# A change to a kernel

A Trainium2 kernel in Tile for eight cores. Each change is traced through the code before it is run; then its result is given, and at the end why.

## The inputs

From the reference program:

~~~python
kernel_name = 'mk_recurrent_d2_jaxref_r8_8caf19'
~~~

The reference program's inputs, by name, type and shape, before any split over the cores:

~~~text
L0_attn_x: bfloat16 [16, 256, 128]
L0_attn_W_w: bfloat16 [384, 128]
L0_attn_W_b: bfloat16 [384]
L0_attn_proj_w: bfloat16 [128, 128]
L0_attn_proj_b: bfloat16 [128]
L0_attn_ln_g: bfloat16 [128]
L0_attn_ln_b: bfloat16 [128]
L0_attn_rpb: bfloat16 [511, 16]
L0_ffn_gate_W: bfloat16 [128, 8]
L0_ffn_gate_b: bfloat16 [8]
L0_ffn_W1: bfloat16 [8, 128, 512]
L0_ffn_b1: bfloat16 [8, 512]
L0_ffn_W2: bfloat16 [8, 512, 128]
L0_ffn_b2: bfloat16 [8, 128]
L1_attn_W_Q: bfloat16 [128, 128]
L1_attn_W_K: bfloat16 [128, 128]
L1_attn_W_V: bfloat16 [128, 128]
L1_ffn_Wr: bfloat16 [128, 8]
L1_ffn_rb: bfloat16 [8]
L1_ffn_W1: bfloat16 [8, 128, 256]
L1_ffn_W2: bfloat16 [8, 256, 128]
L1_ffn_W3: bfloat16 [8, 128, 256]
L1_ffn_Ws1: bfloat16 [128, 256]
L1_ffn_Ws2: bfloat16 [256, 128]
L1_ffn_Ws3: bfloat16 [128, 256]
~~~

## The kernel

This version passes the check below. Parts that the changes do not touch are left out, as marked.

~~~python
import numpy as np
import ml_dtypes
from contextlib import ExitStack
import concourse.bass as bass
import concourse.tile as tile
from concourse import mybir
F32 = mybir.dt.float32
F16 = mybir.dt.float16
BF = mybir.dt.bfloat16
AF = mybir.ActivationFunctionType
ALU = mybir.AluOpType
AX = mybir.AxisListType
PERM = np.arange(256).reshape(128, 2).T.reshape(256)
def input_shard_spec():
    return {"L0_attn_x": (("core_a", "core_b", "hbm"), None, None)}
def _constants():
    p = np.arange(128)
    ident = np.eye(128, dtype=np.float32)
    flip = np.eye(128, dtype=np.float32)[::-1].copy()
    upper = (p[:, None] <= p[None, :]).astype(np.float32)
    cb1 = np.concatenate([ident, flip, upper], axis=1).astype(ml_dtypes.bfloat16)
    n = PERM.astype(np.float64)
    decay = 0.9 ** np.abs(n[:, None] - n[None, :])
    decay = decay.reshape(2, 128, 256).transpose(1, 0, 2).reshape(128, 512).astype(ml_dtypes.bfloat16)
    d = 128
    scale_vec = (np.arange(0, d, 2, dtype=np.float64) + 0.4 * d) / (1.4 * d)
    power = np.arange(256, dtype=np.float64) / 512.0
    scale = scale_vec[None, :] ** power[:, None]
    inv_freq = 1.0 / 10000.0 ** (np.arange(64, dtype=np.float64) / 64)
    sinus = np.arange(256, dtype=np.float64)[:, None] * inv_freq[None, :]
    rep = lambda a: np.repeat(a, 2, axis=-1).T[:, PERM]
    tabs = [np.cos(sinus) * scale, np.sin(sinus) * scale, np.cos(sinus) / scale, np.sin(sinus) / scale]
    tabs = np.concatenate([rep(a) for a in tabs], axis=1).astype(np.float16)
    iota = (np.arange(1024) + 1.0).astype(np.float16).reshape(1, 1024)
    masks = np.stack([((p % 32) // 8 == m) for m in range(4)], axis=1)
    prior = np.broadcast_to(np.arange(8, 0, -1), (128, 8))
    eoff = np.broadcast_to(128 * np.arange(8), (128, 8))
    scol = p[:, None] + 1 + 128 * np.arange(8)[None, :]
    cf = np.concatenate([masks, prior, eoff, scol], axis=1).astype(np.float32)
    blk = (np.arange(1024)[None, :] // 128 == np.arange(8)[:, None]).astype(ml_dtypes.bfloat16)
    return cb1, decay, tabs, iota, cf, blk
def kernel(tc, ins, outs):
    nc = tc.nc
    out = outs[0]
    ins = {k: v[tuple(slice(None) for _ in v.shape)] for k, v in ins.items()}
    consts = [nc.inline_tensor(a, name=n) for a, n in zip(_constants(), ("c_b", "c_decay", "c_tabs", "c_iota", "c_f", "c_blk"))]
    cb_d, decay_d, tabs_d, iota_d, cf_d, blk_d = consts
    with ExitStack() as st:
        st.enter_context(nc.allow_non_contiguous_dma(reason="small parameter loads"))
        st.enter_context(nc.allow_low_precision(reason="bf16 activations"))
        wp = st.enter_context(tc.tile_pool(name="weights", bufs=1))
        sp = st.enter_context(tc.tile_pool(name="work", bufs=2))
        dp = st.enter_context(tc.tile_pool(name="dram", bufs=1, space=bass.MemoryType.DRAM))
        pbig = st.enter_context(tc.tile_pool(name="pbig", bufs=2, space=bass.MemoryType.PSUM))
        pps = st.enter_context(tc.tile_pool(name="pps", bufs=4, space=bass.MemoryType.PSUM))
        def big():
            return pbig.tile([128, 1024], F32, name="big", tag="big")
        def ps(dt=F32):
            return pps.tile([128, 512 if dt == F32 else 1024], dt, name="ps", tag="ps")
        V, S, G, T = nc.vector, nc.scalar, nc.gpsimd, nc.tensor
# ... lines 61 to 64 left out
        xs = [wp.tile([128, 2, 128], BF, name=f"xs{b}") for b in range(2)]
        cb = wp.tile([128, 384], BF, name="cb")
        ident, flip, upper = cb[:, 0:128], cb[:, 128:256], cb[:, 256:384]
        ww = wp.tile([128, 3, 128], BF, name="ww")
        rp = wp.tile([128, 2, 16], BF, name="rp")
        cf = wp.tile([128, 28], F32, name="cf")
        hm, prior, eoff, scol = cf[:, 0:4], cf[:, 4:12], cf[:, 12:20], cf[:, 20:28]
        wb3 = wp.tile([128, 3], BF, name="wb3")
        gw = wp.tile([128, 8], BF, name="gw")
        iot = wp.tile([128, 1024], F16, name="iot")
        pw = wp.tile([128, 128], BF, name="pw")
        rowp = wp.tile([128, 128], BF, name="rowp")
        blk = wp.tile([128, 1024], BF, name="blk")
        b1 = wp.tile([128, 512], BF, name="b1")
        w1 = wp.tile([128, 8, 512], BF, name="w1")
        w2 = wp.tile([128, 8, 4, 128], BF, name="w2")
        b2 = wp.tile([128, 1024], BF, name="b2")
        wq = wp.tile([128, 128], BF, name="wq")
        wk = wp.tile([128, 128], BF, name="wk")
        wv = wp.tile([128, 128], BF, name="wv")
        wr = wp.tile([128, 8], BF, name="wr")
        tabs = wp.tile([128, 1024], F16, name="tabs")
        dec = wp.tile([128, 512], BF, name="dec")
        m1 = wp.tile([128, 9, 256], BF, name="m1")
        m3 = wp.tile([128, 9, 256], BF, name="m3")
        m2 = wp.tile([128, 9, 2, 128], BF, name="m2")
        EB = wp.tile([128, 16, 256], BF, name="EB")
        erd = dp.tile([16, 384], BF, name="erd")
        ER = wp.tile([16, 384], BF, name="ER")
        qtab, ktab = tabs[:, 0:512], tabs[:, 512:1024]
        decay = dec[:].rearrange("p (a k) -> p a k", a=2)
        EBv = EB[:].rearrange("p (jj a mm b) q -> p jj a mm b q", jj=2, a=2, mm=2)
        def bcast_load(q, name, src, n):
            t = wp.tile([128, n], BF, name=name)
            q(out=t[:], in_=src.rearrange("(o d) -> o d", o=1).broadcast_to([128, n]))
            return t
        MS = tc.manual_schedule
        ET = mybir.EngineType
        with MS(engines={ET.SP}):
            ld(out=xs[0][:], in_=x_d[0].rearrange("(p i) d -> p i d", i=2))
            ld(out=xs[1][:], in_=x_d[1].rearrange("(p i) d -> p i d", i=2))
# ... lines 106 to 112 left out
        with MS(engines={ET.SP}):
# ... lines 114 to 116 left out
        ones = wp.tile([128, 128], BF, name="ones")
        V.memset(ones[:], 1.0)
        fl = wp.tile([128, 69], BF, name="fl")
        nhalf = wp.tile([128, 4], F32, name="nhalf")
        G.memset(nhalf[:], -0.5)
        def stats(srcs, tag):
            n = len(srcs)
            st6 = sp.tile([128, n, 6], F32, name="st6", tag=tag + "6")
            mv = sp.tile([128, n, 2], F32, name="mv", tag=tag + "mv")
            rs = sp.tile([128, n], F32, name="rs", tag=tag + "rs")
            for i in range(n):
                V.bn_stats(out=st6[:, i, :], in_=srcs[i])
            for i in range(n):
                V.bn_aggr(out=mv[:, i, :], in_=st6[:, i, :])
            ve = sp.tile([128, n], F32, name="ve", tag=tag + "ve")
            V.tensor_scalar_add(out=ve[:], in0=mv[:, :, 1], scalar1=1e-5)
            G.tensor_tensor(out=rs[:], in0=ve[:], in1=nhalf[:, 0:n], op=ALU.pow)
            return mv, rs
        def normalise(dsts, srcs, mv, rs):
            for i, (dst, src) in enumerate(zip(dsts, srcs)):
                V.tensor_scalar(out=dst, in0=src, scalar1=mv[:, i, 0:1], scalar2=rs[:, i : i + 1], op0=ALU.subtract, op1=ALU.mult)
        two = lambda t: [t[:, i, :] for i in range(2)]
        def evac(eng, dst, src):
            if eng == "v":
                V.tensor_copy(out=dst, in_=src)
            else:
                S.copy(out=dst, in_=src)
        def trans(dst, srcs, eng="v", perm=None):
            p = ps(BF)
            n = len(srcs)
            for i, s in enumerate(srcs):
                T.transpose(p[:, i * 128 : (i + 1) * 128], s, ident if perm is None else perm)
            evac(eng, dst, p[:, 0 : n * 128])
        def trans_nat(dst, srcs, eng, perm=None):
            p = ps(BF)
            for i, s in enumerate(srcs):
                T.transpose(p[:, i * 128 : (i + 1) * 128], s, ident if perm is None else perm)
            evac(eng, dst.rearrange("d (p i) -> d i p", i=2), p[:, 0:256].rearrange("d (i p) -> d i p", i=2))
        bc3 = lambda t, n: t.rearrange("p (o e) -> p o e", o=1).broadcast_to([128, n, 8])
        bl3 = lambda t, n: t.rearrange("p (i o) -> p i o", o=1).broadcast_to([128, n, 8])
        def first_max(lv, n, dst, tag):
            mx = sp.tile([128, n], F32, name="mx", tag=tag + "mx")
            V.reduce_max(out=mx[:], in_=lv, axis=AX.X)
            eq = sp.tile([128, n, 8], F32, name="eq", tag=tag + "eq")
            V.tensor_tensor(out=eq[:], in0=lv, in1=bl3(mx[:], n), op=ALU.is_equal)
            V.tensor_mul(out=eq[:], in0=eq[:], in1=bc3(prior, n))
            pm = sp.tile([128, n], F32, name="pm", tag=tag + "pm")
            V.reduce_max(out=pm[:], in_=eq[:], axis=AX.X)
            V.tensor_tensor(out=dst, in0=eq[:], in1=bl3(pm[:], n), op=ALU.is_equal)
        start_order = MS(engines={ET.DVE, ET.Activation, ET.Pool, ET.PE})
        start_order.__enter__()
        isq = float(1.0 / np.sqrt(128.0))
        G.memset(ER[:, 0:128], 0.0)
        G.memset(fl[:, 68:69], 1.0)
        vs = [wp.tile([128, 2, 16, 9], BF, name=f"vs{b}") for b in range(2)]
        xT = [wp.tile([128, 256], BF, name=f"xT{b}") for b in range(2)]
        xn = [wp.tile([128, 2, 128], BF, name=f"xn{b}") for b in range(2)]
        xnT = [wp.tile([128, 256], BF, name=f"xnT{b}") for b in range(2)]
        xnR = [wp.tile([128, 256], BF, name=f"xnR{b}") for b in range(2)]
        qT = [wp.tile([128, 256], BF, name=f"qT{b}") for b in range(2)]
        km = [[wp.tile([128, 256], BF, name=f"km{m}_{b}") for m in range(4)] for b in range(2)]
        h0 = wp.tile([128, 4, 1024], BF, name="h0")
        scr = wp.tile([128, 1], F32, name="scr")
        S.activation(out=scr[:], in_=ones[:, 0:1], func=AF.Exp)
# ... lines 181 to 193 left out
        gc = wp.tile([128, 8], F32, name="gc")
        V.scalar_tensor_tensor(out=gc[:], in0=gps[:, 0:8], scalar=-1.0 / 128, in1=gw[:], op0=ALU.mult, op1=ALU.add)
        wbf = wp.tile([128, 3], F32, name="wbf")
        V.tensor_copy(out=wbf[:], in_=wb3[:])
        gh = wp.tile([128, 2, 8], BF, name="gh")
        V.tensor_copy(out=gh[:, 0, :], in_=gc[:])
        normalise(two(xn[0]), two(xs[0]), mv0[0], rs0[0])
        V.tensor_sub(out=gh[:, 1, :], in0=gc[:], in1=gh[:, 0, :])
        normalise(two(xn[1]), two(xs[1]), mv0[1], rs0[1])
        kbm = wp.tile([128, 4], F32, name="kbm")
        V.tensor_scalar_mul(out=kbm[:], in0=hm, scalar1=wbf[:, 1:2])
        wT = wp.tile([128, 384], BF, name="wT")
# ... lines 206 to 210 left out
        for i in range(4):
            for k in range(2):
                T.matmul(lps[:, i * 8 : i * 8 + 8], lhsT=xT[i // 2][:, (i % 2) * 128 : (i % 2) * 128 + 128], rhs=gh[:, k, :], start=(k == 0), stop=(k == 1))
        def keys_queries(b, engines):
            p = ps()
            T.matmul(p[:, 0:256], lhsT=wT[:, 0:128], rhs=xnT[b][:], start=True, stop=True)
            T.matmul(p[:, 256:512], lhsT=wT[:, 128:256], rhs=xnR[b][:], start=True, stop=True)
            ops = [lambda e: (S.activation(out=qT[b][:], in_=p[:, 0:256], func=AF.Identity, bias=wbf[:, 0:1]) if e == "s" else V.tensor_scalar_add(out=qT[b][:], in0=p[:, 0:256], scalar1=wbf[:, 0:1]))]
            for m in range(4):
                def op(e, m=m):
                    if e == "s":
                        S.activation(out=km[b][m][:], in_=p[:, 256:512], func=AF.Identity, bias=kbm[:, m : m + 1], scale=hm[:, m : m + 1])
                    else:
                        V.tensor_scalar(out=km[b][m][:], in0=p[:, 256:512], scalar1=wbf[:, 1:2], scalar2=hm[:, m : m + 1], op0=ALU.add, op1=ALU.mult)
                ops.append(op)
            for e, op in zip(engines, ops):
                op(e)
        def values(b, eng):
            p = ps()
            for i in range(2):
                T.matmul(p[:, i * 128 : (i + 1) * 128], lhsT=xnR[b][:, i * 128 : (i + 1) * 128], rhs=wT[:, 256:384], start=True, stop=True)
            evac(eng, vs[b][:, :, :, 0:8], p[:, 0:256].rearrange("p (i h d) -> p i h d", i=2, h=16))
        keys_queries(0, "sssss")
        lg = wp.tile([128, 4, 8], F32, name="lg")
        for i in range(4):
            V.scalar_tensor_tensor(out=lg[:, i, :], in0=lps[:, i * 8 : i * 8 + 8], scalar=rs0[i // 2][:, i % 2 : i % 2 + 1], in1=gb[:], op0=ALU.mult, op1=ALU.add)
        mk = wp.tile([128, 4, 8], BF, name="mk")
# ... lines 238 to 241 left out
        rmx = wp.tile([16, 2], F32, name="rmx")
        V.reduce_max(out=rmx[:, 0:1], in_=rps[0:16, 0:256], axis=AX.X)
        pe2 = wp.tile([128, 2, 4, 8], F32, name="pe2")
        V.tensor_mul(out=pe2[:, 1], in0=mk[:], in1=bc3(eoff, 4))
        ch = wp.tile([16, 1], F32, name="ch")
        V.tensor_scalar(out=ch[:], in0=rmx[:, 0:1], scalar1=rps[0:16, 0:1], scalar2=-0.5, op0=ALU.add, op1=ALU.mult)
# ... lines 248 to 251 left out
        S.activation(out=ER[:, 128:384], in_=rps[0:16, 0:256], func=AF.Exp, bias=ch[:], scale=1.0)
        def scores0(b, t):
# ... lines 254 to 272 left out
            e = sp.tile([128, 1024], BF, name="e", tag="e", bufs=12)
# ... lines 274 to 276 left out
            EBT[b].append((ev, eb))
        def mask0(b, t):
            ev, eb = EBT[b][t]
            (G if t in POOL_T[b] else V).tensor_mul(out=ev, in0=ev, in1=eb)
        POOL_T = ((0, 1), (0, 2))
        EBT = [[], []]
# ... lines 283 to 285 left out
        V.tensor_mul(out=pe2[:, 0], in0=cps[:, 0:32].rearrange("p (i e) -> p i e", i=4), in1=mk[:])
        po = wp.tile([128, 2, 4], F32, name="po")
        V.reduce_sum(out=po[:], in_=pe2[:], axis=AX.X)
        slot = wp.tile([128, 4], F32, name="slot")
        V.tensor_add(out=slot[:], in0=po[:, 0, :], in1=po[:, 1, :])
# ... lines 291 to 293 left out
        for i in range(4):
            t = wp.tile([128, 1024], BF, name=f"Pd{i}")
            V.tensor_scalar(out=t[:], in0=iot[:], scalar1=slot[:, i : i + 1], scalar2=None, op0=ALU.is_equal)
            Pd.append(t)
        V.tensor_reduce(out=rmx[:, 1:2], in_=rps[0:16, 0:256], axis=AX.X, op=ALU.min)
        with MS(engines={ET.SP}):
# ... lines 300 to 330 left out
        xe = [wp.tile([128, 512], BF, name=f"xe{hf}") for hf in range(2)]
# ... lines 332 to 338 left out
        pob = wp.tile([128, 2, 4], BF, name="pob")
        V.tensor_copy(out=pob[:], in_=po[:])
        V.tensor_scalar(out=fl[:, 64:68], in0=po[:, 0, :], scalar1=128.5, scalar2=None, op0=ALU.is_lt)
        w1v = w1[:].rearrange("p e (q c) -> p e c q", c=4)
        def experts_in(hf, c2):
            hs = slice(hf * 512, hf * 512 + 512)
            hp = big()
# ... lines 346 to 360 left out
        projT = wp.tile([128, 128], BF, name="projT")
        trans(projT[:], [pw[:]], "v")
        lng2 = wp.tile([128, 128], BF, name="lng2")
        lnb2 = wp.tile([128, 128], BF, name="lnb2")
        G.tensor_scalar_mul(out=lng2[:], in0=lng[:], scalar1=0.5)
        G.tensor_scalar_mul(out=lnb2[:], in0=lnb[:], scalar1=0.5)
        brow = wp.tile([128, 128], BF, name="brow")
        bps = ps()
        T.matmul(bps[:, 0:128], lhsT=wb3[:, 2:3].broadcast_to([128, 128]), rhs=projT[:], start=True, stop=True)
        V.tensor_add(out=brow[:], in0=bps[:, 0:128], in1=rowp[:])
        bc = lambda t: t[:].rearrange("p (o d) -> p o d", o=1).broadcast_to([128, 2, 128])
        def project0(xn_, on, gates, dst):
            ga, gx = gates
            y = ps()
            oT = sp.tile([128, 256], BF, name="oT", tag="oT")
            trans(oT[:], [on[:, i, :] for i in range(2)], "v")
            for i in range(2):
                sl = slice(i * 128, i * 128 + 128)
                T.matmul(y[:, sl], lhsT=ident, rhs=xn_[:, i, :], start=True, stop=False)
                T.matmul(y[:, sl], lhsT=ident, rhs=brow[:], start=False, stop=False)
                T.matmul(y[:, sl], lhsT=oT[:].rearrange("d (p i) -> d i p", i=2)[:, i, :], rhs=projT[:], start=False, stop=True)
            yv = y[:, 0:256].rearrange("p (i d) -> p i d", i=2)
            mv, rs = stats(two(yv), "sy")
            yc = sp.tile([128, 2, 128], F32, name="yc", tag="yc")
            for i in range(2):
                V.scalar_tensor_tensor(out=yc[:, i, :], in0=yv[:, i, :], scalar=mv[:, i, 0:1], in1=ga[:, i, :], op0=ALU.subtract, op1=ALU.mult)
            for i in range(2):
                V.scalar_tensor_tensor(out=dst[:, i, :], in0=yc[:, i, :], scalar=rs[:, i : i + 1], in1=gx[:, i, :], op0=ALU.mult, op1=ALU.add)
        def attention0(b):
            o_ps = pps.tile([128, 2, 16, 9], F32, name="o_ps", tag="ps")
            for h in range(16):
                j, m = h // 4, h % 4
                e0 = E0[b][(j // 2) * 2 + m // 2]
                o0 = (j % 2) * 512 + (m % 2) * 256
                e1 = E0[b][4 + j // 2]
                o1 = (j % 2) * 512 + m * 128
                T.matmul(o_ps[:, 0, h, :], lhsT=e0[:, o0 : o0 + 128], rhs=vs[b][:, 1, h, :], start=True, stop=True)
                T.matmul(o_ps[:, 1, h, :], lhsT=e0[:, o0 + 128 : o0 + 256], rhs=vs[b][:, 1, h, :], start=True, stop=False)
                T.matmul(o_ps[:, 1, h, :], lhsT=e1[:, o1 : o1 + 128], rhs=vs[b][:, 0, h, :], start=False, stop=True)
            rc = sp.tile([128, 2, 16], F32, name="rc", tag="rc")
            V.reciprocal(out=rc[:], in_=o_ps[:, :, :, 8])
            on = sp.tile([128, 2, 128], BF, name="on", tag="on")
            for i in range(2):
                V.tensor_mul(out=on[:, i, :].rearrange("p (h d) -> p h d", h=16), in0=o_ps[:, i, :, 0:8], in1=rc[:, i, :].rearrange("p (h o) -> p h o", o=1).broadcast_to([128, 16, 8]))
            cl = sp.tile([128, 2, 16], F32, name="cl", tag="cl")
            V.tensor_scalar(out=cl[:], in0=o_ps[:, :, :, 8], scalar1=1e-17, scalar2=1e35, op0=ALU.max, op1=ALU.min)
            V.tensor_tensor(out=fl[:, 32 * b : 32 * b + 32].rearrange("p (i h) -> p i h", i=2), in0=cl[:], in1=o_ps[:, :, :, 8], op=ALU.is_equal)
            return on
        def gate(fo_ap, xs_):
            th = sp.tile([128, 256], BF, name="th", tag="th")
            S.activation(out=th[:], in_=fo_ap, func=AF.Tanh, scale=0.5)
            g2 = sp.tile([128, 2, 128], BF, name="g2", tag="g2")
            V.scalar_tensor_tensor(out=g2[:].rearrange("p i d -> p (i d)"), in0=th[:], scalar=1.0, in1=fo_ap, op0=ALU.add, op1=ALU.mult)
            ga = sp.tile([128, 2, 128], BF, name="ga", tag="ga")
            V.tensor_mul(out=ga[:], in0=g2[:], in1=bc(lng2))
            V.tensor_mul(out=g2[:], in0=g2[:], in1=bc(lnb2))
            gx = sp.tile([128, 2, 128], F32, name="gx", tag="gx")
            V.tensor_add(out=gx[:], in0=g2[:], in1=xs_)
            return ga, gx
        x1 = [wp.tile([128, 2, 128], F32, name=f"x1_{b}") for b in range(2)]
        PT = wp.tile([128, 8, 512], BF, name="PT")
        ye = [wp.tile([128, 512], BF, name=f"ye{hf}") for hf in range(2)]
        slb = ps()
        for i in range(4):
            for k in range(2):
                T.matmul(slb[:, i * 128 : i * 128 + 128], lhsT=pob[:, k, i : i + 1].broadcast_to([128, 128]), rhs=ident, start=(k == 0), stop=(k == 1))
        sl16 = wp.tile([128, 512], F16, name="sl16")
        evac("v", sl16[:], slb[:])
        for e in range(8):
            V.tensor_scalar(out=PT[:, e, :], in0=sl16[:], scalar1=scol[:, e : e + 1], scalar2=None, op0=ALU.is_equal)
        def experts_mid(hf):
            yp = ps()
            for e4 in range(4):
                e = hf * 4 + e4
                for c in range(4):
                    T.matmul(yp[:, e4 * 128 : e4 * 128 + 128], lhsT=h0[:, c, e * 128 : e * 128 + 128], rhs=w2[:, e, c, :], start=(c == 0), stop=(c == 3))
            V.tensor_add(out=ye[hf][:], in0=yp[:], in1=b2[:, hf * 512 : hf * 512 + 512])
        def experts_out(b, fo):
            for i in range(2 * b, 2 * b + 2):
                for e in range(8):
                    T.matmul(fo[:, i * 128 : i * 128 + 128], lhsT=PT[:, e, i * 128 : i * 128 + 128], rhs=ye[e // 4][:, (e % 4) * 128 : (e % 4) * 128 + 128], start=(e == 0), stop=(e == 7))
            return gate(fo[:, b * 256 : b * 256 + 256], xs[b][:])
        experts_mid(0)
        for t in range(2):
# ... lines 445 to 452 left out
        gates = [experts_out(b, fo) for b in range(2)]
        project0(xn[0], on0[0], gates[0], x1[0])
        on0.append(attention0(1))
        project0(xn[1], on0[1], gates[1], x1[1])
        rg = wp.tile([16, 2], F32, name="rg")
        V.tensor_scalar_add(out=rg[:], in0=rmx[:], scalar1=ch[:])
        rg2 = wp.tile([16, 2], F32, name="rg2")
        V.tensor_scalar(out=rg2[:], in0=rg[:], scalar1=-80.0, scalar2=30.0, op0=ALU.max, op1=ALU.min)
        V.tensor_tensor(out=rg2[:], in0=rg2[:], in1=rg[:], op=ALU.is_equal)
        V.tensor_mul(out=fl[0:16, 68:69], in0=rg2[:, 0:1], in1=rg2[:, 1:2])
        fps = ps()
        T.matmul(fps[0:1, 0:69], lhsT=ones[:, 0:1], rhs=fl[:], start=True, stop=True)
        fsum = wp.tile([1, 1], F32, name="fsum")
        V.reduce_sum(out=fsum[:], in_=fps[0:1, 0:69], axis=AX.X)
        flag = wp.tile([1, 1], mybir.dt.int32, name="flag")
        V.tensor_scalar(out=flag[:], in0=fsum[:], scalar1=8831.5, scalar2=None, op0=ALU.is_lt)
        fv = nc.values_load(flag[0:1, 0:1], min_val=0, max_val=1)
        def scaled(w_ap, tokens, dst, eng):
            dg = sp.tile([128, 8, 128], BF, name="dg", tag="dg")
            G.affine_select(
                out=dg[:], in_=w_ap.rearrange("p (e o) -> p e o", o=1).broadcast_to([128, 8, 128]),
                compare_op=ALU.is_equal, fill=0.0, base=0, pattern=[[0, 8], [-1, 128]], channel_multiplier=1,
            )
            for hf in range(2):
                p = ps()
                T.matmul(p[:], lhsT=tokens, rhs=dg[:, hf * 4 : hf * 4 + 4, :], start=True, stop=True)
                evac("v" if hf == eng else "s", dst[:, hf * 4 : hf * 4 + 4, :], p[:].rearrange("p (e t) -> p e t", e=4))
        def fallback():
            un = lambda shape, dt, name: sp.tile(shape, dt, name=name, tag=name, bufs=1)
            xsu, xnu, mku = un([128, 512], BF, "xsu"), un([128, 512], BF, "xnu"), un([128, 32], BF, "mku")
            xnTu, xnRu, x1u = un([128, 512], BF, "xnTu"), un([128, 512], BF, "xnRu"), un([128, 512], F32, "x1u")
            for b in range(2):
                sl = slice(b * 256, b * 256 + 256)
                G.tensor_copy(out=xsu[:, sl], in_=xs[b][:].rearrange("p i d -> p (i d)"))
                G.tensor_copy(out=xnu[:, sl], in_=xn[b][:].rearrange("p i d -> p (i d)"))
                G.tensor_copy(out=xnTu[:, sl], in_=xnT[b][:])
                G.tensor_copy(out=xnRu[:, sl], in_=xnR[b][:])
            G.tensor_copy(out=mku[:], in_=mk[:].rearrange("p i e -> p (i e)"))
            with tc.For_i(0, 2) as bi:
# ... lines 492 to 509 left out
                for blkq in range(2):
# ... lines 511 to 513 left out
                    for j in range(4):
# ... lines 515 to 535 left out
                        for m in range(4):
                            for k in range(2):
                                T.matmul(op[:, m * 8 : m * 8 + 8], lhsT=pT[:, 2 * m + k, :], rhs=vn[:, k, (4 * j + m) * 8 : (4 * j + m) * 8 + 8], start=(k == 0), stop=(k == 1))
                        V.tensor_copy(out=on[:, 1 - blkq, 32 * j : 32 * j + 32], in_=op[:, 0:32])
                xm = sp.tile([128, 8, 256], BF, name="xm", tag="lo", bufs=1)
                mT = un([8, 256], BF, "mT")
                p = ps(BF)
                for i in range(2):
                    T.transpose(p[0:8, i * 128 : (i + 1) * 128], mkc[:, i * 8 : i * 8 + 8], ident)
                    scaled(mkc[:, i * 8 : i * 8 + 8], xnc[:, i * 128 : i * 128 + 128], xm[:, :, i * 128 : i * 128 + 128], i)
                V.tensor_copy(out=mT[:], in_=p[0:8, 0:256])
                h = un([128, 4, 256], BF, "hd")
                for c in range(4):
# ... lines 549 to 551 left out
                    T.matmul(hp[:, 0:256], lhsT=b1[0:8, :].rearrange("e (q c) -> e c q", c=4)[:, c, :], rhs=mT[:], start=False, stop=True)
                    S.activation(out=h[:, c, :], in_=hp[:, 0:256], func=AF.Gelu)
                fo = ps()
                for i in range(2):
                    pr = un([128, 8, 128], BF, "pr")
                    for hf in range(2):
# ... lines 558 to 561 left out
                        V.tensor_add(out=t[:], in0=yp[:], in1=b2[:, hf * 512 : hf * 512 + 512])
                        V.tensor_mul(out=pr[:, hf * 4 : hf * 4 + 4, :], in0=t[:].rearrange("p (e d) -> p e d", e=4), in1=mkc[:, i * 8 + hf * 4 : i * 8 + hf * 4 + 4].rearrange("p (e o) -> p e o", o=1).broadcast_to([128, 4, 128]))
                    for e in range(8):
                        T.matmul(fo[:, i * 128 : i * 128 + 128], lhsT=ident, rhs=pr[:, e, :], start=(e == 0), stop=(e == 7))
                gates = gate(fo[:, 0:256], xsc[:].rearrange("p (i d) -> p i d", i=2))
                x1c = un([128, 2, 128], F32, "x1c")
                project0(xnc[:].rearrange("p (i d) -> p i d", i=2), on, gates, x1c)
                V.tensor_copy(out=x1u[:, bass.ds(bi * 256, 256)], in_=x1c[:].rearrange("p i d -> p (i d)"))
            for b in range(2):
                V.tensor_copy(out=x1[b][:].rearrange("p i d -> p (i d)"), in_=x1u[:, b * 256 : b * 256 + 256])
        with tc.If(fv > 0):
            fallback()
        wrot = wp.tile([128, 2, 128], BF, name="wrot")
        for i, w in enumerate((wq, wk)):
            src = w[:].rearrange("p (h two) -> p h two", two=2)
            dst = wrot[:, i, :].rearrange("p (h two) -> p h two", two=2)
            G.tensor_scalar_mul(out=dst[:, :, 0], in0=src[:, :, 1], scalar1=-1.0)
            G.tensor_copy(out=dst[:, :, 1], in_=src[:, :, 0])
        m1v = m1[:].rearrange("p e (q c) -> p e c q", c=2)
        m3v = m3[:].rearrange("p e (q c) -> p e c q", c=2)
        def qkv1(nT):
            qk = []
            for i, (w, tab) in enumerate(((wq, qtab), (wk, ktab))):
                p = ps()
                T.matmul(p[:, 0:256], lhsT=w[:], rhs=nT[:], start=True, stop=True)
                T.matmul(p[:, 256:512], lhsT=wrot[:, i, :], rhs=nT[:], start=True, stop=True)
                t = sp.tile([128, 512], BF, name="qkt", tag="qkt")
                V.tensor_mul(out=t[:], in0=p[:], in1=tab)
                r = sp.tile([128, 256], BF, name="qk", tag=f"qk{i}")
                V.tensor_add(out=r[:], in0=t[:, 0:256], in1=t[:, 256:512])
                qk.append(r)
            q, k = qk
            s_ps = ps()
            for i in range(2):
                T.matmul(s_ps[:, i * 256 : i * 256 + 256], lhsT=q[:, i * 128 : i * 128 + 128], rhs=k[:], start=True, stop=True)
            mx = sp.tile([128, 2], F32, name="mx1", tag="mx1")
            V.reduce_max(out=mx[:], in_=s_ps[:].rearrange("p (i k) -> p i k", i=2), axis=AX.X, negate=True)
            pe = sp.tile([128, 2, 256], BF, name="pe", tag="pe")
            sm = sp.tile([128, 2], F32, name="sm", tag="sm")
            for i in range(2):
                S.activation(out=pe[:, i, :], in_=s_ps[:, i * 256 : i * 256 + 256], func=AF.Exp, bias=mx[:, i : i + 1], scale=1.0, accum_out=sm[:, i : i + 1])
            return pe, sm
        def values1(nT):
            vp = ps()
            for i in range(2):
                T.matmul(vp[:, i * 128 : i * 128 + 128], lhsT=nT[:, i * 128 : i * 128 + 128], rhs=wv[:], start=True, stop=True)
            v = sp.tile([128, 2, 128], BF, name="v", tag="v")
            S.copy(out=v[:].rearrange("p i d -> p (i d)"), in_=vp[:, 0:256])
            return v
        def mix1(pe, sm, v):
            rc = sp.tile([128, 2], F32, name="rc1", tag="rc1")
            V.reciprocal(out=rc[:], in_=sm[:])
            V.tensor_mul(out=pe[:], in0=pe[:], in1=decay)
            pT = sp.tile([128, 2, 256], BF, name="pT", tag="pT")
            trans(pT[:].rearrange("p a q -> p (a q)"), [pe[:, i, k * 128 : k * 128 + 128] for k in range(2) for i in range(2)], "v")
            op = ps()
            for i in range(2):
                for k2 in range(2):
                    T.matmul(op[:, i * 128 : i * 128 + 128], lhsT=pT[:, k2, i * 128 : i * 128 + 128], rhs=v[:, k2, :], start=(k2 == 0), stop=(k2 == 1))
            s1 = sp.tile([128, 2, 128], BF, name="s1", tag="s1t")
            for i in range(2):
                V.tensor_scalar_mul(out=s1[:, i, :], in0=op[:, i * 128 : i * 128 + 128], scalar1=rc[:, i : i + 1])
            return s1
        def gate_part(nT, g0_, ng):
            vb = big()
            for e in range(g0_, g0_ + ng):
                for c in range(2):
                    o = (e - g0_) * 512 + c * 256
                    T.matmul(vb[:, o : o + 256], lhsT=m3v[:, e, c, :], rhs=nT[:], start=True, stop=True)
            sl = sp.tile([128, 1024], BF, name="sl", tag="sl", bufs=3)
            S.activation(out=sl[:, 0 : ng * 512], in_=vb[:, 0 : ng * 512], func=AF.Silu)
            return sl
        def ffn1(b, nT, xw):
            acc = ps()
            for g0_, ng in ((8, 1), (0, 2), (2, 2), (4, 2), (6, 2)):
                sl = gate_part(nT, g0_, ng)
                for e in range(g0_, g0_ + ng):
                    ub = ps()
                    for c in range(2):
                        T.matmul(ub[:, c * 256 : c * 256 + 256], lhsT=m1v[:, e, c, :], rhs=(xw[:, e, :] if e < 8 else nT[:]), start=True, stop=True)
                    hh = sp.tile([128, 2, 256], BF, name="hh", tag="hh", bufs=3)
                    o = (e - g0_) * 512
                    V.tensor_mul(out=hh[:].rearrange("p c t -> p (c t)"), in0=ub[:], in1=sl[:, o : o + 512])
                    for i in range(2):
                        for c in range(2):
                            T.matmul(acc[:, i * 128 : i * 128 + 128], lhsT=hh[:, c, i * 128 : i * 128 + 128], rhs=m2[:, e, c, :], start=(e == 8 and c == 0 and i == 0), stop=(e == 7 and c == 1), skip_group_check=True)
            gg = sp.tile([128, 2, 128], BF, name="gg", tag="gg")
            S.activation(out=gg[:].rearrange("p i d -> p (i d)"), in_=acc[:, 0:256], func=AF.Silu)
            return gg
        mine = [wp.tile([128, 256], BF, name=f"mine{b}") for b in range(2)]
        every = [wp.tile([128, 8, 256], BF, name=f"every{b}") for b in range(2)]
        with tc.collective(replica_groups=[list(range(8))], shared_outs=[every[0][:], every[1][:]], sems=2) as cc:
            x1t = two(x1[0]) + two(x1[1])
            mv, rs = stats(x1t, "s1")
            n1 = [wp.tile([128, 2, 128], BF, name=f"n1_{b}") for b in range(2)]
            normalise(two(n1[0]) + two(n1[1]), x1t, mv, rs)
            nT = [wp.tile([128, 256], BF, name=f"nT{b}") for b in range(2)]
            for b in range(2):
                trans(nT[b][:], two(n1[b]), "s")
            pes = [qkv1(nT[b]) for b in range(2)]
            lp = ps()
            for i in range(4):
                T.matmul(lp[:, i * 8 : i * 8 + 8], lhsT=nT[i // 2][:, (i % 2) * 128 : (i % 2) * 128 + 128], rhs=wr[:], start=True, stop=True)
            wide = lambda name, dt=F32: wp.tile([128, 4, 8], dt, name=name)
            l, lr, ma, mb, df, dm, wg = wide("l"), wide("lr"), wide("ma"), wide("mb"), wide("df"), wide("dm"), wide("wg", BF)
            V.tensor_scalar_mul(out=l[:], in0=lp[:, 0:32].rearrange("p (i e) -> p i e", i=4), scalar1=isq)
            V.tensor_add(out=lr[:], in0=l[:], in1=bc3(rb[:], 4))
            first_max(lr[:], 4, ma[:], "t1")
            V.scalar_tensor_tensor(out=lr[:], in0=ma[:], scalar=-1e30, in1=lr[:], op0=ALU.mult, op1=ALU.add)
            first_max(lr[:], 4, mb[:], "t2")
            V.tensor_sub(out=df[:], in0=ma[:], in1=mb[:])
            V.tensor_mul(out=dm[:], in0=df[:], in1=l[:])
            dl = wp.tile([128, 4], F32, name="dl")
            V.reduce_sum(out=dl[:], in_=dm[:], axis=AX.X)
            th1 = wp.tile([128, 4], F32, name="th1")
            S.activation(out=th1[:], in_=dl[:], func=AF.Tanh, scale=0.5)
            V.tensor_add(out=ma[:], in0=ma[:], in1=mb[:])
            V.tensor_mul(out=df[:], in0=df[:], in1=bl3(th1[:], 4))
            V.tensor_add(out=df[:], in0=df[:], in1=ma[:])
            V.tensor_scalar_mul(out=wg[:], in0=df[:], scalar1=0.5)
            xw = []
            for b in range(2):
                t = wp.tile([128, 8, 256], BF, name=f"xw{b}")
                for i in range(2):
                    scaled(wg[:, 2 * b + i, :], n1[b][:, i, :], t[:, :, i * 128 : i * 128 + 128], i)
                xw.append(t)
            s1 = []
            for b in range(2):
                s1.append(mix1(*pes[b], values1(nT[b])))
            for b in range(2):
                gg = ffn1(b, nT[b], xw[b])
                V.tensor_mul(out=s1[b][:], in0=s1[b][:], in1=gg[:])
                V.tensor_add(out=mine[b][:].rearrange("p (i d) -> p i d", i=2), in0=s1[b][:], in1=x1[b][:])
                cc.remote_dma_broadcast_einops(every[b][:], mine[b][:], remote_sem=cc.sems[b], repeat="R p f -> S p R f")
            ov = out.rearrange("(r b) (p i) d -> b p r (i d)", b=2, i=2)
            for b in range(2):
                cc.wait_inc(cc.sems[b], 16, acquire=[every[b][:]])
                for g in range(2):
                    (nc.sync if g else nc.scalar).dma_start(out=ov[b][:, 4 * g : 4 * g + 4, :], in_=every[b][:, 4 * g : 4 * g + 4, :])
~~~

## The check

Each version is built for the chip and then run in the instruction-level simulator with its race detector on. The run must end, and the outputs must be finite and agree with the reference within bounds. A version can fail by a data race, a semaphore race, a deadlock, NaN or inf, wrong values, a read of memory that it has not written, or a refusal by the build. The simulator fills memory that was never written with NaN and refuses most reads of bytes that still belong to an earlier tile. Tile gives a tile its slot at its first write; tiles of one tag take their slots in the order in which the code first writes them, while other ready work may be reordered; a deadlock over slots is found when the kernel is built.

## Change 1, to the kernel above

~~~diff
--- before.py
+++ after.py
@@ -36,7 +36,8 @@
     prior = np.broadcast_to(np.arange(8, 0, -1), (128, 8))
     eoff = np.broadcast_to(128 * np.arange(8), (128, 8))
     scol = p[:, None] + 1 + 128 * np.arange(8)[None, :]
-    cf = np.concatenate([masks, prior, eoff, scol], axis=1).astype(np.float32)
+    ecol = np.broadcast_to(np.arange(8), (128, 8))
+    cf = np.concatenate([masks, prior, eoff, scol, ecol], axis=1).astype(np.float32)
     blk = (np.arange(1024)[None, :] // 128 == np.arange(8)[:, None]).astype(ml_dtypes.bfloat16)
     return cb1, decay, tabs, iota, cf, blk
 def kernel(tc, ins, outs):
@@ -67,7 +68,7 @@
         ident, flip, upper = cb[:, 0:128], cb[:, 128:256], cb[:, 256:384]
         ww = wp.tile([128, 3, 128], BF, name="ww")
         rp = wp.tile([128, 2, 16], BF, name="rp")
-        cf = wp.tile([128, 28], F32, name="cf")
+        cf = wp.tile([128, 36], F32, name="cf")
         hm, prior, eoff, scol = cf[:, 0:4], cf[:, 4:12], cf[:, 12:20], cf[:, 20:28]
         wb3 = wp.tile([128, 3], BF, name="wb3")
         gw = wp.tile([128, 8], BF, name="gw")
@@ -453,6 +454,129 @@
         gates = [experts_out(b, fo) for b in range(2)]
         project0(xn[0], on0[0], gates[0], x1[0])
         on0.append(attention0(1))
+        wrot = wp.tile([128, 2, 128], BF, name="wrot")
+        for i, w in enumerate((wq, wk)):
+            src = w[:].rearrange("p (h two) -> p h two", two=2)
+            dst = wrot[:, i, :].rearrange("p (h two) -> p h two", two=2)
+            G.tensor_scalar_mul(out=dst[:, :, 0], in0=src[:, :, 1], scalar1=-1.0)
+            G.tensor_copy(out=dst[:, :, 1], in_=src[:, :, 0])
+        m1v = m1[:].rearrange("p e (q c) -> p e c q", c=2)
+        m3v = m3[:].rearrange("p e (q c) -> p e c q", c=2)
+        n1 = [wp.tile([128, 2, 128], BF, name=f"n1_{b}") for b in range(2)]
+        nT = [wp.tile([128, 256], BF, name=f"nT{b}") for b in range(2)]
+        wg = [wp.tile([128, 2, 8], BF, name=f"wg{b}") for b in range(2)]
+        s1 = [wp.tile([128, 2, 128], BF, name=f"s1_{b}") for b in range(2)]
+        xw = [wp.tile([128, 8, 256], BF, name=f"xw{b}") for b in range(2)]
+        ecol = cf[:, 28:36]
+        def norm1(b):
+            x1t = two(x1[b])
+            mv, rs = stats(x1t, "s1")
+            yield
+            normalise(two(n1[b]), x1t, mv, rs)
+            trans(nT[b][:], two(n1[b]), "s")
+            yield
+        def route1(b):
+            lp = ps()
+            for i in range(2):
+                T.matmul(lp[:, i * 8 : i * 8 + 8], lhsT=nT[b][:, i * 128 : i * 128 + 128], rhs=wr[:], start=True, stop=True)
+            wide = lambda n, dt=F32: sp.tile([128, 2, 8], dt, name=n, tag=n)
+            l, lr, m8, ma, df, th = wide("l"), wide("lr"), wide("m8"), wide("ma"), wide("df"), wide("thr")
+            i8 = wide("i8", mybir.dt.uint16)
+            lv = lp[:, 0:16].rearrange("p (i e) -> p i e", i=2)
+            V.scalar_tensor_tensor(out=lr[:], in0=lv, scalar=isq, in1=bc3(rb[:], 2), op0=ALU.mult, op1=ALU.add)
+            V.tensor_scalar_mul(out=l[:], in0=lv, scalar1=isq)
+            yield
+            for i in range(2):
+                V.max(out=m8[:, i, :], in_=lr[:, i, :])
+            for i in range(2):
+                V.max_index(out=i8[:, i, :], in_max=m8[:, i, :], in_values=lr[:, i, :])
+            yield
+            e2 = sp.tile([128, 2, 2, 8], F32, name="e2", tag="e2")
+            V.tensor_tensor(
+                out=e2[:], in0=ecol.rearrange("p (a k e) -> p a k e", a=1, k=1).broadcast_to([128, 2, 2, 8]),
+                in1=i8[:, :, 0:2].rearrange("p i (k o) -> p i k o", o=1).broadcast_to([128, 2, 2, 8]), op=ALU.is_equal,
+            )
+            yield
+            V.tensor_add(out=ma[:], in0=e2[:, :, 0, :], in1=e2[:, :, 1, :])
+            yield
+            V.tensor_mul(out=df[:], in0=ma[:], in1=l[:])
+            yield
+            dl = sp.tile([128, 2], F32, name="dl", tag="dl")
+            V.reduce_sum(out=dl[:], in_=df[:], axis=AX.X)
+            yield
+            V.scalar_tensor_tensor(out=df[:], in0=bl3(dl[:], 2), scalar=-0.5, in1=l[:], op0=ALU.mult, op1=ALU.add)
+            S.activation(out=th[:], in_=df[:], func=AF.Tanh)
+            V.tensor_scalar_mul(out=ma[:], in0=ma[:], scalar1=0.5)
+            yield
+            V.scalar_tensor_tensor(out=wg[b][:], in0=th[:], scalar=1.0, in1=ma[:], op0=ALU.add, op1=ALU.mult)
+            yield
+        def weigh1(b):
+            for i in range(2):
+                t = sp.tile([128, 8, 128], BF, name="dg", tag="dg")
+                (G if i else V).tensor_mul(
+                    out=t[:], in0=n1[b][:, i, :].rearrange("p (o d) -> p o d", o=1).broadcast_to([128, 8, 128]),
+                    in1=wg[b][:, i, :].rearrange("p (e o) -> p e o", o=1).broadcast_to([128, 8, 128]),
+                )
+                p = ps(BF)
+                for e in range(8):
+                    T.transpose(p[:, e * 128 : e * 128 + 128], t[:, e, :], ident)
+                S.copy(out=xw[b][:, :, i * 128 : i * 128 + 128], in_=p[:].rearrange("p (e t) -> p e t", e=8))
+                yield
+        def mix1(b):
+            qk = []
+            for i, (w, tab) in enumerate(((wq, qtab), (wk, ktab))):
+                p = ps()
+                T.matmul(p[:, 0:256], lhsT=w[:], rhs=nT[b][:], start=True, stop=True)
+                T.matmul(p[:, 256:512], lhsT=wrot[:, i, :], rhs=nT[b][:], start=True, stop=True)
+                t = sp.tile([128, 512], BF, name="qkt", tag="qkt")
+                V.tensor_mul(out=t[:], in0=p[:], in1=tab)
+                r = sp.tile([128, 256], BF, name="qk", tag=f"qk{i}")
+                qk.append(r)
+                yield
+                V.tensor_add(out=r[:], in0=t[:, 0:256], in1=t[:, 256:512])
+                yield
+            q, k = qk
+            s_ps = ps()
+            for i in range(2):
+                T.matmul(s_ps[:, i * 256 : i * 256 + 256], lhsT=q[:, i * 128 : i * 128 + 128], rhs=k[:], start=True, stop=True)
+            yield
+            mx = sp.tile([128, 2], F32, name="mx1", tag="mx1")
+            V.reduce_max(out=mx[:], in_=s_ps[:].rearrange("p (i k) -> p i k", i=2), axis=AX.X, negate=True)
+            yield
+            pe = sp.tile([128, 2, 256], BF, name="pe", tag="pe")
+            sm = sp.tile([128, 2], F32, name="sm", tag="sm")
+            for i in range(2):
+                S.activation(out=pe[:, i, :], in_=s_ps[:, i * 256 : i * 256 + 256], func=AF.Exp, bias=mx[:, i : i + 1], scale=1.0, accum_out=sm[:, i : i + 1])
+            vp = ps()
+            for i in range(2):
+                T.matmul(vp[:, i * 128 : i * 128 + 128], lhsT=nT[b][:, i * 128 : i * 128 + 128], rhs=wv[:], start=True, stop=True)
+            v = sp.tile([128, 2, 128], BF, name="v", tag="v")
+            S.copy(out=v[:].rearrange("p i d -> p (i d)"), in_=vp[:, 0:256])
+            G.tensor_mul(out=pe[:], in0=pe[:], in1=decay)
+            yield
+            rc = sp.tile([128, 2], F32, name="rc1", tag="rc1")
+            V.reciprocal(out=rc[:], in_=sm[:])
+            pT = sp.tile([128, 2, 256], BF, name="pT", tag="pT")
+            trans(pT[:].rearrange("p a q -> p (a q)"), [pe[:, i, k * 128 : k * 128 + 128] for k in range(2) for i in range(2)], "v")
+            yield
+            op = ps()
+            for i in range(2):
+                for k2 in range(2):
+                    T.matmul(op[:, i * 128 : i * 128 + 128], lhsT=pT[:, k2, i * 128 : i * 128 + 128], rhs=v[:, k2, :], start=(k2 == 0), stop=(k2 == 1))
+            for i in range(2):
+                S.activation(out=s1[b][:, i, :], in_=op[:, i * 128 : i * 128 + 128], func=AF.Copy, scale=rc[:, i : i + 1])
+            yield
+        def run(*gens):
+            gens = list(gens)
+            while gens:
+                for g in list(gens):
+                    if next(g, g) is g:
+                        gens.remove(g)
+        def first1(b):
+            run(norm1(b))
+            run(route1(b), mix1(b))
+            run(weigh1(b))
+        first1(0)
         project0(xn[1], on0[1], gates[1], x1[1])
         rg = wp.tile([16, 2], F32, name="rg")
         V.tensor_scalar_add(out=rg[:], in0=rmx[:], scalar1=ch[:])
@@ -569,130 +693,63 @@
                 V.tensor_copy(out=x1u[:, bass.ds(bi * 256, 256)], in_=x1c[:].rearrange("p i d -> p (i d)"))
             for b in range(2):
                 V.tensor_copy(out=x1[b][:].rearrange("p i d -> p (i d)"), in_=x1u[:, b * 256 : b * 256 + 256])
+            first1(0)
         with tc.If(fv > 0):
             fallback()
-        wrot = wp.tile([128, 2, 128], BF, name="wrot")
-        for i, w in enumerate((wq, wk)):
-            src = w[:].rearrange("p (h two) -> p h two", two=2)
-            dst = wrot[:, i, :].rearrange("p (h two) -> p h two", two=2)
-            G.tensor_scalar_mul(out=dst[:, :, 0], in0=src[:, :, 1], scalar1=-1.0)
-            G.tensor_copy(out=dst[:, :, 1], in_=src[:, :, 0])
-        m1v = m1[:].rearrange("p e (q c) -> p e c q", c=2)
-        m3v = m3[:].rearrange("p e (q c) -> p e c q", c=2)
-        def qkv1(nT):
-            qk = []
-            for i, (w, tab) in enumerate(((wq, qtab), (wk, ktab))):
-                p = ps()
-                T.matmul(p[:, 0:256], lhsT=w[:], rhs=nT[:], start=True, stop=True)
-                T.matmul(p[:, 256:512], lhsT=wrot[:, i, :], rhs=nT[:], start=True, stop=True)
-                t = sp.tile([128, 512], BF, name="qkt", tag="qkt")
-                V.tensor_mul(out=t[:], in0=p[:], in1=tab)
-                r = sp.tile([128, 256], BF, name="qk", tag=f"qk{i}")
-                V.tensor_add(out=r[:], in0=t[:, 0:256], in1=t[:, 256:512])
-                qk.append(r)
-            q, k = qk
-            s_ps = ps()
-            for i in range(2):
-                T.matmul(s_ps[:, i * 256 : i * 256 + 256], lhsT=q[:, i * 128 : i * 128 + 128], rhs=k[:], start=True, stop=True)
-            mx = sp.tile([128, 2], F32, name="mx1", tag="mx1")
-            V.reduce_max(out=mx[:], in_=s_ps[:].rearrange("p (i k) -> p i k", i=2), axis=AX.X, negate=True)
-            pe = sp.tile([128, 2, 256], BF, name="pe", tag="pe")
-            sm = sp.tile([128, 2], F32, name="sm", tag="sm")
-            for i in range(2):
-                S.activation(out=pe[:, i, :], in_=s_ps[:, i * 256 : i * 256 + 256], func=AF.Exp, bias=mx[:, i : i + 1], scale=1.0, accum_out=sm[:, i : i + 1])
-            return pe, sm
-        def values1(nT):
-            vp = ps()
-            for i in range(2):
-                T.matmul(vp[:, i * 128 : i * 128 + 128], lhsT=nT[:, i * 128 : i * 128 + 128], rhs=wv[:], start=True, stop=True)
-            v = sp.tile([128, 2, 128], BF, name="v", tag="v")
-            S.copy(out=v[:].rearrange("p i d -> p (i d)"), in_=vp[:, 0:256])
-            return v
-        def mix1(pe, sm, v):
-            rc = sp.tile([128, 2], F32, name="rc1", tag="rc1")
-            V.reciprocal(out=rc[:], in_=sm[:])
-            V.tensor_mul(out=pe[:], in0=pe[:], in1=decay)
-            pT = sp.tile([128, 2, 256], BF, name="pT", tag="pT")
-            trans(pT[:].rearrange("p a q -> p (a q)"), [pe[:, i, k * 128 : k * 128 + 128] for k in range(2) for i in range(2)], "v")
-            op = ps()
-            for i in range(2):
-                for k2 in range(2):
-                    T.matmul(op[:, i * 128 : i * 128 + 128], lhsT=pT[:, k2, i * 128 : i * 128 + 128], rhs=v[:, k2, :], start=(k2 == 0), stop=(k2 == 1))
-            s1 = sp.tile([128, 2, 128], BF, name="s1", tag="s1t")
-            for i in range(2):
-                V.tensor_scalar_mul(out=s1[:, i, :], in0=op[:, i * 128 : i * 128 + 128], scalar1=rc[:, i : i + 1])
-            return s1
-        def gate_part(nT, g0_, ng):
-            vb = big()
-            for e in range(g0_, g0_ + ng):
+        def ffn1(b):
+            acc = ps()
+            sls = {}
+            def gate_part(g0_, ng):
+                vb = big()
+                for e in range(g0_, g0_ + ng):
+                    for c in range(2):
+                        o = (e - g0_) * 512 + c * 256
+                        T.matmul(vb[:, o : o + 256], lhsT=m3v[:, e, c, :], rhs=nT[b][:], start=True, stop=True)
+                sl = sp.tile([128, 1024], BF, name="e", tag="e", bufs=12)
+                S.activation(out=sl[:, 0 : ng * 512], in_=vb[:, 0 : ng * 512], func=AF.Silu)
+                for e in range(g0_, g0_ + ng):
+                    sls[e] = sl[:, (e - g0_) * 512 : (e - g0_) * 512 + 512]
+            def up_part(e):
+                ub = ps()
                 for c in range(2):
-                    o = (e - g0_) * 512 + c * 256
-                    T.matmul(vb[:, o : o + 256], lhsT=m3v[:, e, c, :], rhs=nT[:], start=True, stop=True)
-            sl = sp.tile([128, 1024], BF, name="sl", tag="sl", bufs=3)
-            S.activation(out=sl[:, 0 : ng * 512], in_=vb[:, 0 : ng * 512], func=AF.Silu)
-            return sl
-        def ffn1(b, nT, xw):
-            acc = ps()
-            for g0_, ng in ((8, 1), (0, 2), (2, 2), (4, 2), (6, 2)):
-                sl = gate_part(nT, g0_, ng)
-                for e in range(g0_, g0_ + ng):
-                    ub = ps()
+                    T.matmul(ub[:, c * 256 : c * 256 + 256], lhsT=m1v[:, e, c, :], rhs=(xw[b][:, e, :] if e < 8 else nT[b][:]), start=True, stop=True)
+                hh = sp.tile([128, 2, 256], BF, name="hh", tag="hh", bufs=3)
+                V.tensor_mul(out=hh[:].rearrange("p c t -> p (c t)"), in0=ub[:], in1=sls[e])
+                return hh
+            def down_part(e, hh):
+                for i in range(2):
                     for c in range(2):
-                        T.matmul(ub[:, c * 256 : c * 256 + 256], lhsT=m1v[:, e, c, :], rhs=(xw[:, e, :] if e < 8 else nT[:]), start=True, stop=True)
-                    hh = sp.tile([128, 2, 256], BF, name="hh", tag="hh", bufs=3)
-                    o = (e - g0_) * 512
-                    V.tensor_mul(out=hh[:].rearrange("p c t -> p (c t)"), in0=ub[:], in1=sl[:, o : o + 512])
-                    for i in range(2):
-                        for c in range(2):
-                            T.matmul(acc[:, i * 128 : i * 128 + 128], lhsT=hh[:, c, i * 128 : i * 128 + 128], rhs=m2[:, e, c, :], start=(e == 8 and c == 0 and i == 0), stop=(e == 7 and c == 1), skip_group_check=True)
+                        T.matmul(acc[:, i * 128 : i * 128 + 128], lhsT=hh[:, c, i * 128 : i * 128 + 128], rhs=m2[:, e, c, :], start=(e == 8 and c == 0 and i == 0), stop=(e == 7 and c == 1), skip_group_check=True)
+            prev = None
+            gate_part(8, 1)
+            gate_part(0, 2)
+            yield
+            for e in (8, 0, 1, 2, 3, 4, 5, 6, 7):
+                hh = up_part(e)
+                if e in (0, 2, 4):
+                    gate_part(e + 2, 2)
+                if prev is not None:
+                    down_part(*prev)
+                prev = (e, hh)
+                yield
+            down_part(*prev)
             gg = sp.tile([128, 2, 128], BF, name="gg", tag="gg")
             S.activation(out=gg[:].rearrange("p i d -> p (i d)"), in_=acc[:, 0:256], func=AF.Silu)
-            return gg
+            yield
+            V.tensor_mul(out=s1[b][:], in0=s1[b][:], in1=gg[:])
+            V.tensor_add(out=mine[b][:].rearrange("p (i d) -> p i d", i=2), in0=s1[b][:], in1=x1[b][:])
+            cc.remote_dma_broadcast_einops(every[b][:], mine[b][:], remote_sem=cc.sems[b], repeat="R p f -> S p R f")
+            yield
         mine = [wp.tile([128, 256], BF, name=f"mine{b}") for b in range(2)]
         every = [wp.tile([128, 8, 256], BF, name=f"every{b}") for b in range(2)]
         with tc.collective(replica_groups=[list(range(8))], shared_outs=[every[0][:], every[1][:]], sems=2) as cc:
-            x1t = two(x1[0]) + two(x1[1])
-            mv, rs = stats(x1t, "s1")
-            n1 = [wp.tile([128, 2, 128], BF, name=f"n1_{b}") for b in range(2)]
-            normalise(two(n1[0]) + two(n1[1]), x1t, mv, rs)
-            nT = [wp.tile([128, 256], BF, name=f"nT{b}") for b in range(2)]
-            for b in range(2):
-                trans(nT[b][:], two(n1[b]), "s")
-            pes = [qkv1(nT[b]) for b in range(2)]
-            lp = ps()
-            for i in range(4):
-                T.matmul(lp[:, i * 8 : i * 8 + 8], lhsT=nT[i // 2][:, (i % 2) * 128 : (i % 2) * 128 + 128], rhs=wr[:], start=True, stop=True)
-            wide = lambda name, dt=F32: wp.tile([128, 4, 8], dt, name=name)
-            l, lr, ma, mb, df, dm, wg = wide("l"), wide("lr"), wide("ma"), wide("mb"), wide("df"), wide("dm"), wide("wg", BF)
-            V.tensor_scalar_mul(out=l[:], in0=lp[:, 0:32].rearrange("p (i e) -> p i e", i=4), scalar1=isq)
-            V.tensor_add(out=lr[:], in0=l[:], in1=bc3(rb[:], 4))
-            first_max(lr[:], 4, ma[:], "t1")
-            V.scalar_tensor_tensor(out=lr[:], in0=ma[:], scalar=-1e30, in1=lr[:], op0=ALU.mult, op1=ALU.add)
-            first_max(lr[:], 4, mb[:], "t2")
-            V.tensor_sub(out=df[:], in0=ma[:], in1=mb[:])
-            V.tensor_mul(out=dm[:], in0=df[:], in1=l[:])
-            dl = wp.tile([128, 4], F32, name="dl")
-            V.reduce_sum(out=dl[:], in_=dm[:], axis=AX.X)
-            th1 = wp.tile([128, 4], F32, name="th1")
-            S.activation(out=th1[:], in_=dl[:], func=AF.Tanh, scale=0.5)
-            V.tensor_add(out=ma[:], in0=ma[:], in1=mb[:])
-            V.tensor_mul(out=df[:], in0=df[:], in1=bl3(th1[:], 4))
-            V.tensor_add(out=df[:], in0=df[:], in1=ma[:])
-            V.tensor_scalar_mul(out=wg[:], in0=df[:], scalar1=0.5)
-            xw = []
-            for b in range(2):
-                t = wp.tile([128, 8, 256], BF, name=f"xw{b}")
-                for i in range(2):
-                    scaled(wg[:, 2 * b + i, :], n1[b][:, i, :], t[:, :, i * 128 : i * 128 + 128], i)
-                xw.append(t)
-            s1 = []
-            for b in range(2):
-                s1.append(mix1(*pes[b], values1(nT[b])))
-            for b in range(2):
-                gg = ffn1(b, nT[b], xw[b])
-                V.tensor_mul(out=s1[b][:], in0=s1[b][:], in1=gg[:])
-                V.tensor_add(out=mine[b][:].rearrange("p (i d) -> p i d", i=2), in0=s1[b][:], in1=x1[b][:])
-                cc.remote_dma_broadcast_einops(every[b][:], mine[b][:], remote_sem=cc.sems[b], repeat="R p f -> S p R f")
+            with MS(engines={ET.DVE, ET.Activation, ET.Pool, ET.PE}):
+                f0, f1 = ffn1(0), ffn1(1)
+                run(norm1(1))
+                next(f0)
+                next(f0)
+                run(route1(1), mix1(1), f0, weigh1(1))
+                run(f1)
             ov = out.rearrange("(r b) (p i) d -> b p r (i d)", b=2, i=2)
             for b in range(2):
                 cc.wait_inc(cc.sems[b], 16, acquire=[every[b][:]])
~~~

### Trace

1. The diff's hunks, in order.
 - `_constants`: `cf` gains `ecol`, 28 to 36 columns; the tile `cf` becomes `[128, 36]`.
 - Before `project0(xn[1], ...)`: `wrot`, `m1v`, `m3v` and the tiles `n1`, `nT`, `xw` move up; new tiles `wg`, `s1`, one per batch; generators `norm1`, `route1`, `weigh1`, `mix1`; helpers `run` and `first1`; a call `first1(0)`. Pool tags: `s1*`, `l`, `lr`, `m8`, `ma`, `df`, `thr`, `i8`, `e2`, `dl`, `dg`, `qkt`, `qk0/1`, `mx1`, `pe`, `sm`, `v`, `rc1`, `pT`; PSUM tag `ps` (4 banks).
 - `fallback` ends with a second `first1(0)`.
 - `ffn1` becomes a generator; gate tiles join tag `e` (12 slots), `big` still feeds them.
 - The collective body: `run(norm1(1))`, `next(f0)` twice, `run(route1(1), mix1(1), f0, weigh1(1))`, `run(f1)`.

2. `cf`: 4 + 8 + 8 + 8 + 8 = 36, which equals the tile width, and `cf[:, 28:36]` is in bounds. The old slices keep their columns. The load of `cf` is on a line left out, so its form is not shown; a load of the whole tile follows the new shape.

3. Operands of `route1`. `lv` is PSUM with `bc3(rb[:], 2)` in SBUF, one PSUM tensor input, within the rule in the Trainium skill's page "PSUM — Partial Sum Buffer". `V.max` takes 8 values and gives 8; `max_index` writes 8 uint16. `e2` compares `ecol`, 0..7, with the first two indices, broadcast to [128,2,2,8]; VectorE converts integers to fp32, exact at this size. The new weight is (1 + tanh(l_e - (l_1+l_2)/2)) * 0.5 on the chosen pair. For the higher expert the difference is (l_1-l_2)/2, the same argument as the old `scale=0.5` on `dl`. The maths closes.

4. GpSimd: `G.tensor_mul(out=pe[:], ...)` and the `i = 1` arm of `weigh1` touch SBUF only. `ps(BF)` holds 1024 bf16 = 2048 bytes, one bank, and eight 128-column transposes fill it exactly. Legal.

5. `first1(0)`: is each tile written before it is read? `run(norm1(0))` finishes, writing `n1[0]` and `nT[0]`. `run(route1(0), mix1(0))` finishes, writing `wg[0]` and `s1[0]`. Only then does `run(weigh1(0))` read `wg[0]`. `wrot` is written just above by GpSimd, from `wq` and `wk`. `x1[0]` comes from `project0(xn[0], ...)`. In `mix1`, `qk.append(r)` precedes the yield, and the add into `r` comes before the score matmul. All closed. The fallback's repeat rewrites batch 0's tiles after `x1` is rewritten, consistently; batch 1 is untouched there.

6. `ffn1(0)` by hand. First `next`: `gate_part(8,1)`, `gate_part(0,2)`, filling `sls[8]`, `sls[0]`, `sls[1]`. Second `next`: e = 8, `up_part(8)`, no down. Third: e = 0, `up_part(0)`, `gate_part(2,2)`, `down_part(8)`, the first write of `acc` with start set. Middle, e = 4: `sls[4]` was filled at e = 2, and `gate_part(6,2)` is issued. Last: e = 7, `down_part(6)`, then `down_part(7)` with stop. `xw[0]` was complete in step 5. `hh` needs two live slots of three.

7. PSUM slots in the mixed run: is a cycle of waits over four banks possible? `acc` holds one from the third step on. `lp`, `p`, `ub` and the transposes' tile are each evacuated by an instruction issued in the same generator step as their matmuls. `s_ps` lives across two yields. That is `acc` + `s_ps` + short-lived tiles, and each short-lived tile has its reader before the next one's writer. No cycle appears. Tag `e` has 12 slots; each batch uses five, and the earlier `E0` tiles are last read in the two `attention0` calls above. Closed.

8. The mixed run: does `weigh1(1)` run after `route1(1)` here, as it did for batch 0? `run` copies the list and calls `next` on each generator once per round: `for g in list(gens): if next(g, g) is g`. All four are members from round 1.
 - Round 1: `route1(1)` issues `lp`, `lr`, `l`; `mix1(1)` issues its first projection; `f0` does e = 0; `weigh1(1)` issues its i = 0 body, reading `n1[1][:, 0, :]` and `wg[1][:, 0, :]`.
 - Round 2: `route1(1)` issues `max` and `max_index`; `weigh1(1)` issues i = 1 on GpSimd, reading `wg[1][:, 1, :]`.
 - Round 3: `route1(1)` makes `e2`; `weigh1(1)` ends.
 - Rounds 4 to 7: `ma`, `df`, `dl`, then the tanh step.
 - Round 8: `V.scalar_tensor_tensor(out=wg[b][:], ...)`, the first write of `wg[1]`.

9. Does any earlier line write `wg[1]`? The printed writer is that one line in `route1`, and the only other uses are `first1(0)` with b = 0, at top level and in the fallback. `wg1` is its own tile in `weights`, so `wg[0]`'s bytes do not serve. Could the scheduler place the read after the write? Dependencies follow the order in which the code issues instructions: the read at round 1 precedes the write at round 8, so the only edge is write after read. Moreover the block runs under `MS(engines={ET.DVE, ...})`, and the two VectorE instructions stand in that order on one queue. Nothing closes the suspicion: the read at round 1 takes bytes with no producer.

10. Consequence: `dg` of batch 1 is `n1[1]` times unwritten `wg[1]`, transposed into `xw[1]`, which `run(f1)` feeds to `up_part`. `xw[1]` itself is written before that. Were the read tolerated, the NaN fill would spread into `mine[1]`; the read itself comes before that.

11. Weighing. Steps 2 to 7 close. Step 9 is certain on every schedule and on every core: `weigh1(1)` reads `wg[1]` seven rounds before its first write. The forecast is a read of memory never written, with NaN in the output as the later form of the same fault, and a build-time complaint about the unwritten tile as a lesser possibility.

Verdict before the run: it reads memory that it has not written, or goes out of bounds (chance of passing: 4 in 100).

### Result

The version read memory that it had not written, or went out of bounds.

~~~text
concourse.bass_interp.WorkerFailure: Worker process crashed during simulation: 1 (exit code 1), 2 (exit code 1), 3 (exit code 1), 4 (exit code 1), 5 (exit code 1), 6 (exit code 1), 7 (exit code 1), 8 (exit code 1)
Worker 1 raised RuntimeError: Attempt to read data for sbuf tensor wg1_825 (id: 140) accessed memory that's uninitialized
(The other workers' errors are in this exception's `raised`, and on stderr.)
~~~

## Trying a fix

Step 9 of the trace found this fault. The message's `wg1_825` is `wg[1]`: `weigh1(1)` reads it in rounds 1 and 2 of the mixed `run`, ahead of the write in round 8. The repair starts `weigh1(1)` only once `route1(1)` is exhausted.

~~~diff
--- before.py
+++ after.py
@@ -749,5 +749,5 @@
                 next(f0)
                 next(f0)
-                run(route1(1), mix1(1), f0, weigh1(1))
+                run((s for g in (route1(1), weigh1(1)) for s in g), mix1(1), f0)
                 run(f1)
             ov = out.rearrange("(r b) (p i) d -> b p r (i d)", b=2, i=2)
~~~

The chained generator issues the `wg[1]` write in round 8, then the two `weigh1(1)` bodies in rounds 9 and 10, and `run(f1)` still follows. No tile is added. In rounds 9 and 10 PSUM tag `ps` holds `acc`, `op` and one transpose tile, within four slots. The unwritten read stopped every core early, so a later fault in the collective part or a value error may still be hidden. Chance of passing: 84 in 100.

The patched version passed the check.

The pass confirms the order of `route1(1)` and `weigh1(1)` in the simulator; the patched version was not run on a chip. The patch cures the fault with no more order than the weights need, and `mix1(1)` and `f0` stay interleaved. `first1` needs no mending. The forecast's "In rounds 9 and 10" is one round too wide: the last instructions that read `acc` and `op` are issued in round 9. No run tested the fallback's repeated `first1(0)` alone.

## Why change 1 failed

Tile takes dependencies from the order in which the code issues instructions, so a tile's producer has to be issued before its consumer; a place in the argument list of `run` orders the generators only within a round. In `first1`, `run(route1(b), mix1(b))` ends before `run(weigh1(b))` begins, which protects batch 0. Before the change, straight-line code wrote `wg` ahead of the `scaled` calls.

A chip would be harmed too, by the code's order: `xw[1]` would be built from whatever bytes the tile held, and `mine[1]` would carry them to every core (not run).

The trace in hindsight. The forecast was right. Step 8 decided it by running the rounds by hand, and recounting the eight yields of `route1` confirms its rounds. Step 9 closed the doubt about another writer. Step 6's "Third: e = 0, `up_part(0)`, `gate_part(2,2)`, `down_part(8)`, the first write of `acc`" holds when recounted, as do step 7's five gate tiles per batch. Step 11's lesser possibility, a build-time complaint, is settled: the build went through and the simulator raised the error. Step 2 rested on the left-out load of `cf`, and said so; the patched version keeps that load and the 36 columns and passes, which settles it for the simulator.

To carry over. When generators are advanced round-robin, count the yields before each read in one and before the write that it needs in another. A consumer listed after its producer in the same `run` call comes behind it only within a round, so that write must fall in the same round or an earlier one.
